# A change to a kernel

A Trainium2 kernel in raw Bass. Each change is traced through the code before it is run; then its result is given, and at the end why.

## The inputs

From the reference program:

~~~python
kernel_name = 'mk_conv_seq_d4_conv_nhwc768_r2_ee526c'
~~~

The reference program's inputs, by name, type and shape:

~~~text
x: float32 [2, 64, 64, 384]
L0_conv_w1: float32 [2, 8, 48, 48]
L0_conv_b1: float32 [2, 8, 48]
L0_conv_w2: float32 [2, 8, 48, 48]
L0_conv_b2: float32 [2, 8, 48]
L1_conv_ln1_g: float32 [384]
L1_conv_ln1_b: float32 [384]
L1_conv_ln2_g: float32 [384]
L1_conv_ln2_b: float32 [384]
L1_conv_w1: float32 [2, 8, 48, 48]
L1_conv_b1: float32 [2, 8, 48]
L1_conv_w2: float32 [2, 8, 48, 48]
L1_conv_b2: float32 [2, 8, 48]
L1_conv_mlp_w1: float32 [384, 1536]
L1_conv_mlp_b1: float32 [1536]
L1_conv_mlp_w2: float32 [1536, 384]
L1_conv_mlp_b2: float32 [384]
L2_conv_w1r: float32 [48, 48]
L2_conv_w1i: float32 [48, 48]
L2_conv_b1: float32 [48, 2]
L2_conv_w2r: float32 [48, 48]
L2_conv_w2i: float32 [48, 48]
L2_conv_b2: float32 [48, 2]
L3_conv_w1: float32 [8, 48, 48, 2]
L3_conv_b1: float32 [8, 48, 2]
L3_conv_w2: float32 [8, 48, 48, 2]
L3_conv_b2: float32 [8, 48, 2]
~~~

## The kernel

This version passes the check below. Parts that the changes do not touch are left out, as marked.

~~~python
from contextlib import ExitStack
import concourse.bass as bass
from concourse import mybir
ALU = mybir.AluOpType
ACT = mybir.ActivationFunctionType
F32 = mybir.dt.float32
F32R = mybir.dt.float32r
P = 128
BATCH, SIDE, CHANNELS = 2, 64, 384
BLOCKS, BLOCK = 8, 48
PAIR = 2 * BLOCK
PAIRS = CHANNELS // PAIR
HALF = SIDE // 2
HIDDEN = 4 * CHANNELS
KC, HC = CHANNELS // P, HIDDEN // P
TOKENS = 4 * P
# ... lines 17 to 25 left out
SPAN = BATCH * HALF
CHAN = 8
CHUNKS = BLOCK // CHAN
ROWCHUNK = 8
ROWCHUNKS = SIDE // ROWCHUNK
# ... lines 31 to 39 stand in the diff
SECOND, BIAS = ROWS, ROWS + PAIR
W_COLS = BIAS + 1
MINUS = W_COLS
# ... lines 43 to 50 stand in the diff
        starts = [sum(sizes[:n]) for n in range(len(sizes))]
        self.groups = list(zip(starts, sizes))
        self.n = len(sizes)
        self.f1_at = [0, 1, 3, 5, 7, 8] if self.full else [0, 1, 3, 4, 6, 7]
        self.f5_at = [2, 3, 4, 5, 6, 7] if self.full else [1, 2, 3, 4, 5, 6]
    def column(self, slot):
# ... lines 57 to 66 stand in the diff
    return LAYER[g // BLOCKS]
def groups_before(g):
    return sum(LAYER[n // BLOCKS].n for n in range(g))
def shrunk_before(g):
    return sum(LAYER[n // BLOCKS].n for n in range(g) if LAYER[n // BLOCKS].shrink)
def buffer_of(unit):
    return unit % 3 if unit < 2 * PAIRS else (unit - 2 * PAIRS) % 3
def uses_before(unit):
    return sum(buffer_of(n) == buffer_of(unit) for n in range(unit))
# ... lines 76 to 82 left out
        body(i, False)
    body(count - 1, True)
def first_of(i):
    return isinstance(i, int) and i == 0
# ... lines 87 to 93 stand in the diff
        def sbr(name, shape):
            return ctx.enter_context(nc.sbuf_tensor(name, shape, F32R))
        def sem(name):
            return ctx.enter_context(nc.semaphore(name))
        after = [nc.dram_tensor(f"after_{n}", (BATCH, SIDE * SIDE, CHANNELS), F32).ap() for n in range(4)]
        layer_in = [x, after[0], after[2], after[3]]
        layer_out = [after[0], after[1], after[3], out]
        const = sb("const", [P, C_COLS])
        lnrow = sb("lnrow", [P, 2, CHANNELS])
        colp = sb("colp", [P, HC + 2 * KC])
# ... lines 104 to 109 stand in the diff
        eps = sb("eps", [P, 1])
        counts = sb("counts", [P, 4])
        w1h = sbr("w1h", [P, KC * HIDDEN])
        xs = [sb("xs0", [P, SIDE, PAIR])]
        with ExitStack() as scope:
            def sb(name, shape, dtype=F32):
                return scope.enter_context(nc.sbuf_tensor(name, shape, dtype))
# ... lines 117 to 123 stand in the diff
            zf = sb("zf", [P, 2, COLS * SIDE])
# ... lines 125 to 131 stand in the diff
                return scope.enter_context(nc.sbuf_tensor(name, shape, dtype))
            om = sb("om", [P, 2, 4, CHANNELS])
            mth = sb("mth", [P, 2, KC, TOKENS], F32R)
            with nc.sbuf_tensor("w1raw", [P, KC * HIDDEN], F32) as w1raw:
                pass
            w1l = sb("w1l", [P, KC * HIDDEN], F32R)
            b2row = sb("b2row", [P, CHANNELS])
            g = sb("g", [P, 2, TOKENS])
            sb("rest", [P, SIDE * PAIR - KC * HIDDEN - CHANNELS - 2 * TOKENS])
            xm = sb("xm", [P, 2, 4, CHANNELS])
            with nc.sbuf_tensor("w2raw", [P, KC * HIDDEN], F32) as w2raw:
                pass
            w2l = sb("w2l", [P, KC * HIDDEN], F32R)
            w2h = sb("w2h", [P, KC * HIDDEN], F32R)
            gl = sb("gl", [P, 4, TOKENS], F32R)
            xh = sb("xh", [P, 2, 4, CHANNELS])
            mt = sb("mt", [P, KC, TOKENS])
            mtl = sb("mtl", [P, 2, KC, TOKENS], F32R)
            gh = sb("gh", [P, 4, TOKENS], F32R)
# ... lines 151 to 168 stand in the diff
        w1_loaded, w1_low = sem("w1_loaded"), sem("w1_low")
        w2_loaded, w2_high, w2_low = sem("w2_loaded"), sem("w2_high"), sem("w2_low")
        m_loaded = [sem("m_loaded0"), sem("m_loaded1")]
        m_stored = [sem("m_stored0"), sem("m_stored1")]
        st2_done, mv2_ready, rs2_step, rstd2_ready = sem("st2_done"), sem("mv2_ready"), sem("rs2_step"), sem("rstd2_ready")
        xh_ready, skip_ready = sem("xh_ready"), sem("skip_ready")
        turned, mt_ready, mt_high, mt_low = sem("turned"), sem("mt_ready"), sem("mt_high"), sem("mt_low")
        mm1_done, g_ready, g_high, g_low = sem("mm1_done"), sem("g_ready"), sem("g_high"), sem("g_low")
        mm2_done, om_ready = sem("mm2_done"), sem("om_ready")
        def basis(col, width=P):
            return const[:, col:col + width]
        ident = basis(C_ID)
        LOADS = 16 * BATCH * PARTS
# ... lines 182 to 188 left out
        def channels(g, k):
            first = g % 2 * BLOCK + k * CHAN
            return xs[buffer_of(g // 2)][:, :, first:first + CHAN].rearrange("p h c -> p c h")
        def tile_view(a, n):
            return a.rearrange("b (n j p) c -> p (b n) j c", p=P, j=4)[:, bass.ds(n, 1)].rearrange("p o j c -> p (o j) c")
        block = ctx.enter_context(nc.Block())
        @block.sync
# ... lines 196 to 203 stand in the diff
                             ).then_inc(x_loaded[buffer_of(unit)], 16)
            def load_unit(unit):
                for part in range(PARTS):
                    for b in range(BATCH):
                        load_rows(unit, b, part)
            def store_unit(unit):
                for part in range(PARTS):
                    sp.wait_ge(res_ready, ROWCHUNKS * (2 * unit + 1) + PART_ROWS // ROWCHUNK * (part + 1))
                    for b in range(BATCH):
                        sp.dma_start(image(layer_out[unit // PAIRS], b, part * PART_ROWS, PART_ROWS, unit),
                                     xs[buffer_of(unit)][b * SIDE:(b + 1) * SIDE,
                                                         part * PART_ROWS:(part + 1) * PART_ROWS, :]
                                     ).then_inc(stored[buffer_of(unit)], 16)
            def wait_stored(unit):
                sp.wait_ge(stored[buffer_of(unit)], LOADS * (uses_before(unit) + 1))
            def split_loads():
                for m in range(WPARTS):
                    if m:
                        sp.wait_ge(wpart_high, m)
                    sp.dma_start(wraw[:, :], w1[m // 2 * P:(m // 2 + 1) * P, m % 2 * WPART:(m % 2 + 1) * WPART]
# ... lines 224 to 231 stand in the diff
                        sp.dma_start(w2raw[:, :].rearrange("p (k n) -> p k n", k=HC),
                                     w2.rearrange("(k p) n -> p k n", p=P)).then_inc(w2_loaded, 16)
                    store_unit(unit)
                    if unit == 2 * PAIRS - 3:
                        wait_stored(unit)
                        sp.dma_start(w1raw[:, :].rearrange("p (k n) -> p k n", k=KC),
                                     w1.rearrange("(k p) n -> p k n", p=P)).then_inc(w1_loaded, 16)
# ... lines 239 to 245 stand in the diff
                wait_stored(2 * PAIRS - 1)
                for r in range(2):
                    sp.dma_start(xm[:, r], tile_view(after[1], r)).then_inc(m_loaded[r], 16)
                sp.dma_start(b2row[:, :], b2.partition_broadcast(P)).then_inc(s_wts, 16)
                def body(i, last):
                    for r in range(2):
                        if last and r == 1:
                            for n in range(2):
                                sp.wait_ge(m_stored[n], 16 * (TILES // 2 - 1))
# ... lines 255 to 257 left out
                        sp.wait_ge(om_ready, 4 * (r + 1) + i * 8)
                        sp.dma_start(tile_view(after[2], 2 * i + r), om[:, r]).then_inc(m_stored[r], 16)
                        if not last:
                            sp.dma_start(xm[:, r], tile_view(after[1], 2 * i + (2 + r))).then_inc(m_loaded[r], 16)
                iterate(sp, TILES // 2, body)
                for r in range(2):
                    sp.wait_ge(m_stored[r], 16 * TILES // 2)
                load_rows(2 * PAIRS, 1, PARTS - 1)
            sp.dma_start(const[:, 0:C_ID], consts[:, 0:C_ID]).then_inc(s_first, 16)
            for n in range(2):
                sp.dma_start(xs[0][n * SIDE:(n + 1) * SIDE, :, 0:BLOCK], image(x, n, 0, SIDE, 0)[:, :, 0:BLOCK]
# ... lines 269 to 292 stand in the diff
        @block.tensor
        def _(pe):
# ... lines 295 to 302 stand in the diff
                    pe.wait_ge(z_ready, n - 1)
                for c in range(CHAN):
                    for a in range(2):
                        mm = pe.matmul(ps[a * SIDE:(a + 1) * SIDE, F1_BANKS[n % 2], c * SPAN:(c + 1) * SPAN],
                                       xn[:, n % RING, c, :], basis(C_D1 + a * SPAN, SPAN), start=True, stop=True)
                mm.then_inc(f1_done, 1)
            def f2(g, t):
                L = layer_of(g)
                if t == 0:
                    pe.wait_ge(z_ready, CHUNKS * (g + 1))
                    if g == 0:
                        pe.wait_ge(s_const, 16)
                        pe.wait_ge(gap_clear, 1)
                start, size = L.groups[t]
                for n in range(size):
                    slot, col = L.column(start + n)
                    for a in range(2):
                        mm = pe.matmul(ps[a * SIDE:a * SIDE + BLOCK, F2_BANK, n * L.kh:(n + 1) * L.kh],
                                       z[:, g % 2, slot, :], basis(col + a * SIDE, L.kh), start=True, stop=True)
                mm.then_inc(f2_done, 1)
            def m1(g, t):
                L = layer_of(g)
# ... lines 325 to 329 left out
                width = L.groups[t][1] * L.kh
                for rows in (slice(0, SIDE), slice(SIDE, ROWS)):
                    mm = pe.matmul(ps[rows, M1_BANK, 0:width], w[unit % 2][0:MIX, g % 2, rows],
                                   zf[0:MIX, n % 2, 0:width], start=True, stop=True)
                mm.then_inc(m1_done, 1)
            def m2(g, t):
                L = layer_of(g)
                n = groups_before(g) + t
                pe.wait_ge(h_ready, n + 1)
                if n >= 1:
                    pe.wait_ge(u_ready, n)
                mix = w[g // 2 % 2]
                start, size = L.groups[t]
                for c in range(size):
                    for a in range(2):
                        col = SECOND + a * BLOCK if start + c < SPAN else (MINUS, SECOND)[a]
                        mm = pe.matmul(ps[a * L.kh:(a + 1) * L.kh, M2_BANK, c * BLOCK:(c + 1) * BLOCK],
# ... lines 347 to 364 stand in the diff
                mm.then_inc(f5_done, 1)
            def f6(g, k):
                n = ROWCHUNKS * g + k
                if k == 0:
# ... lines 369 to 379 stand in the diff
                for k in range(CHUNKS):
                    f1(first, k)
                for g in range(first, last):
                    L = layer_of(g)
                    for t in range(L.n):
# ... lines 385 to 388 left out
                        done, k = rows_at(g, t)
# ... lines 390 to 401 left out
                m1(g, layer_of(g).n - 1)
                for k in range(1, 4):
                    f6(g - 1, k)
                m2(g, layer_of(g).n - 1)
                f6(g - 1, 4)
# ... lines 407 to 413 stand in the diff
                if k == 0:
                    pe.wait_ge(xh_ready, 4 * (r + 1) + i * 8)
                if k >= 2:
                    pe.wait_ge(mt_ready, KC * r + k - 1 + i * (2 * KC))
                for j in range(4):
                    mm = pe.transpose(ps[:, TURN_BANKS[k % 2], j * P:(j + 1) * P],
                                      xh[:, r, j, k * P:(k + 1) * P], ident)
                mm.then_inc(turned, 1)
            def token_mlp():
                def first(r, i, n):
                    if n == 0:
                        pe.wait_ge(mt_low, KC * (r + 1) + i * (2 * KC))
# ... lines 426 to 429 left out
                    for k in range(KC):
                        at = slice(k * HIDDEN + n * P, k * HIDDEN + (n + 1) * P)
                        for m, (a, b) in enumerate([(w1h, mth), (w1h, mtl), (w1l, mth)]):
                            mm = pe.matmul(ps[:, MM1_BANKS[n % 2], :], a[:, at], b[:, r, k, :],
                                           start=k == 0 and m == 0, stop=k == KC - 1 and m == 2)
                    mm.then_inc(mm1_done, 1)
                def second(r, i, n):
# ... lines 437 to 441 left out
                    at = slice(n * CHANNELS, (n + 1) * CHANNELS)
                    for j in range(4):
                        part = slice(j * P, (j + 1) * P)
                        for m, (a, b) in enumerate([(gh, w2h), (gh, w2l), (gl, w2h)]):
                            mm = pe.matmul(ps[:, MM2_BANKS[j], 0:CHANNELS], a[:, n % 4, part], b[:, at],
# ... lines 447 to 469 left out
        @block.scalar
        def _(act):
            def f1(g, k):
                n = CHUNKS * g + k
                act.wait_ge(f1_done, n + 1)
# ... lines 475 to 495 stand in the diff
                act.wait_ge(m1_done, n + 1)
# ... lines 497 to 520 stand in the diff
                    for t in range(L.n):
                        if t:
                            m1(g, t - 1)
                        elif g > first:
# ... lines 525 to 533 stand in the diff
                        if g == 1 and 1 <= t <= WPARTS:
                            split(t - 1)
# ... lines 536 to 545 stand in the diff
                               bias=colp[:, HC + KC + k:HC + KC + k + 1]).then_inc(mt_ready, 1)
            def token_mlp():
                def first(r, i, n):
                    act.wait_ge(mm1_done, HC * r + n + 1 + i * (2 * HC))
                    wait_past(act, g_low, HC * r + n - 1 + i * (2 * HC))
                    act.activation(g[:, n % 2, :], ps[:, MM1_BANKS[n % 2], :], ACT.Gelu,
                                   bias=colp[:, n:n + 1]).then_inc(g_ready, 1)
                    act.wait_ge(g_ready, HC * r + n + 1 + i * (2 * HC))
                    act.activation(gh[:, n % 4, :], g[:, n % 2, :], ACT.Copy).then_inc(g_high, 1)
# ... lines 555 to 563 left out
                for n in range(HC):
                    at = slice(n * CHANNELS, (n + 1) * CHANNELS)
# ... lines 566 to 574 left out
        def _(dve):
            def m2(g, t):
                L = layer_of(g)
                dve.wait_ge(m2_done, groups_before(g) + t + 1)
                start, size = L.groups[t]
                to = u[0:2 * L.kh, g % 2, :, start:start + size]
                data = ps[0:2 * L.kh, M2_BANK, 0:size * BLOCK]
                turned = data.rearrange("p (s c) -> p c s", c=BLOCK)
                if L.shrink:
                    part = clamp[0:2 * L.kh, 0:size * BLOCK]
                    dve.tensor_scalar(part, data, LAMBDA, -LAMBDA, ALU.min, ALU.max).then_inc(clamped, 1)
# ... lines 586 to 593 stand in the diff
                if L.norm and k == 0:
                    dve.wait_ge(sum_ready, CHUNKS * (g - BLOCKS + 1))
                dve.wait_ge(f6_done, n + 1)
# ... lines 597 to 629 stand in the diff
                    dve.wait_ge(wpart_high, WPARTS)
                low, raw, high = (a[:, :].rearrange("p (k n) -> p k n", k=KC)[:, :, n * P:(n + 1) * P]
                                  for a in (w1l, w1raw, w1h))
# ... lines 633 to 642 stand in the diff
                        done, k = rows_at(g, t)
                        if done >= first and k is not None:
                            f6(done, k)
                        if t:
                            m2(g, t - 1)
# ... lines 648 to 654 stand in the diff
                            split_first(L.n * (g - last + 2) + t - 4)
                g = last - 1
                for k in range(1, 4):
                    f6(g - 1, k)
                m2(g, layer_of(g).n - 1)
# ... lines 660 to 683 left out
            def split_second(n):
                dve.wait_ge(w2_high, n + 1)
                at = slice(n * CHANNELS, (n + 1) * CHANNELS)
# ... lines 687 to 720 left out
            dve.memset(ps[HALF:SIDE, F2_BANK, :], 0.0).then_inc(gap_clear, 1)
# ... lines 722 to 725 left out
            dve.memset(ps[HALF:SIDE, F2_BANK, :], 0.0).then_inc(gap_clear, 1)
            spectral(*SEGMENTS[2])
        @block.gpsimd
        def _(pool):
            pool.memset(power[:, :], -0.5).then_inc(rs_step, 1)
# ... lines 731 to 743 stand in the diff
                real = C_SIGN + (2 if gelu else 1)
                pool.tensor_scalar(row[:, :, SECOND:imag], one[:, :, SECOND:imag], const[0:ROWS, real:real + 1], None,
                                   ALU.mult).then_inc(w_ready, 1)
                if gelu:
                    pool.tensor_scalar(row[:, :, imag:BIAS], one[:, :, imag:BIAS],
                                       const[0:ROWS, C_SIGN + 3:C_SIGN + 4], None, ALU.mult).then_inc(w_ready, 1)
                else:
                    pool.tensor_copy(row[:, :, imag:BIAS], one[:, :, imag:BIAS]).then_inc(w_ready, 1)
                pool.tensor_copy(row[:, :, BIAS:W_COLS], one[:, :, BIAS:W_COLS]).then_inc(w_ready, 1)
                pool.tensor_scalar(row[:, :, MINUS:W_ALL], one[:, :, imag:BIAS], const[0:ROWS, C_SIGN + 4:C_SIGN + 5],
                                   None, ALU.mult).then_inc(w_ready, 1)
            def turn(g, k):
                unit = g // 2
                if k == 0:
                    if g == 0:
                        pool.wait_ge(x_first, 16 * BATCH)
                    elif g % 2 == 0 or unit == 0:
                        pool.wait_ge(x_loaded[buffer_of(unit)], LOADS * (uses_before(unit) + 1))
                n = CHUNKS * g + k
                if n >= RING:
                    pool.wait_ge(f1_done, n - RING + 1)
# ... lines 765 to 786 stand in the diff
                with pool.Fori(0, TILES // 2) as i:
                    root2(0, i)
                    root2(1, i)
            def spectral(first, last):
                for g in range(first, last):
                    for k in range(CHUNKS):
                        if layer_of(g).norm:
# ... lines 794 to 807 stand in the diff
            for k in range(ROWCHUNKS):
# ... lines 809 to 814 stand in the diff
def host_constants():
    import numpy as np
    n, f = np.arange(SIDE), 2 * np.pi / SIDE
    half = np.arange(HALF)
    col = np.stack([np.cos(f * np.outer(n, half)), -np.sin(f * np.outer(n, half))], 1)
    col[:, 1, 0] = (-1.0) ** n
    d1 = np.einsum("wak,bd->bwakd", col, np.eye(BATCH)).reshape(P, 2 * SPAN)
# ... lines 822 to 824 left out
    d6 = np.einsum("akw,bd->akbdw", inv, np.eye(BATCH)).reshape(P, P)
    c, s = np.cos(f * np.outer(n, n)), np.sin(f * np.outer(n, n))
    o = np.zeros((SIDE, SIDE))
    d2 = np.block([[c, -s], [s, c]])
    d2a, d2b = np.block([[c, -s], [o, o]]), np.block([[o, o], [c, -s]])
    d5 = np.block([[c, s], [-s, c]])
    d5h = np.concatenate([d5[0:HALF], d5[SIDE:SIDE + HALF], np.zeros((SIDE, P))], 0)
    sign = np.ones((P, 5))
    sign[SIDE:SIDE + BLOCK, 0] = -1
# ... lines 834 to 840 stand in the diff
    t = np.zeros((BLOCKS, ROWS, W_COLS), np.float32)
    for row in range(2):
        rows = slice(row * SIDE, row * SIDE + BLOCK)
        for to in range(2):
            t[:, rows, to * SIDE:to * SIDE + BLOCK] = w1[row ^ to]
            t[:, rows, SECOND + to * BLOCK:SECOND + (to + 1) * BLOCK] = w2[row ^ to]
# ... lines 847 to 852 stand in the diff
    import concourse.bacc as bacc
    from concourse.bass_utils import run_bass_kernel_spmd
    a = {k: np.asarray(t) for k, t in inputs.items()}
    def all_blocks(t):
        return np.broadcast_to(t, (BLOCKS,) + t.shape)
    spectral = np.stack([
# ... lines 859 to 864 left out
        pack_spectral([a["L3_conv_w1"][..., n] for n in range(2)], [a["L3_conv_b1"][..., n] for n in range(2)],
                      [a["L3_conv_w2"][..., n] for n in range(2)], [a["L3_conv_b2"][..., n] for n in range(2)], 1.0)])
    arrays = {
# ... lines 868 to 873 stand in the diff
        "w1": a["L1_conv_mlp_w1"],
        "w2": a["L1_conv_mlp_w2"],
        "b2": a["L1_conv_mlp_b2"],
# ... lines 877 to 884 left out
~~~

## The check

Each version is built for the chip and then run in the instruction-level simulator with its race detector on. The run must end, and the outputs must be finite and agree with the reference within bounds. A version can fail by a data race, a semaphore race, a deadlock, NaN or inf, wrong values, a read of memory that it has not written, or a refusal by the build. The simulator fills memory that was never written with NaN and refuses most reads of bytes that still belong to an earlier tile. The race detector takes semaphore waits and drains, with what follows from them, as order. Queue order serves between TensorE's matmuls and transposes, except in the row-tile case below; on another engine it does not order a compute instruction's write after an earlier compute instruction's read, whatever the distance. It also counts as data races, when nothing orders them, two engines on one PSUM bank and 32-partition quadrant, reads included; two matmuls from different row tiles of one tiling mode into one bank and quadrant; and two Pool instructions in which different Q7 cores both read or both write the same 16 partitions, the cores being counted from each operand's start partition. A wait on an engine's compute instruction covers its earlier compute instructions. Most reads of SBUF or PSUM bytes last written under another tensor's name are refused, padding included.

## Change 1, to the kernel above

~~~diff
--- before.py
+++ after.py
@@ -31,9 +31,10 @@
 PARTS = 4
 PART_ROWS = SIDE // PARTS
 COLS = 8
-RING = 3
-(C_D1, C_ID, C_D2, C_D2A, C_D2B, C_D5, C_D5H, C_D6A, C_D6B) = [P * n for n in range(9)]
-C_SIGN = 9 * P
+RING = CHUNKS
+STATS = PAIRS + 1
+(C_D1, C_ID, C_D2, C_D2A, C_D2B, C_D5, C_D5H, C_D6) = [P * n for n in range(8)]
+C_SIGN = 8 * P
 C_COLS = C_SIGN + 5
 ROWS = ONE_ROW + 1
 MIX = SIDE + BLOCK
@@ -43,8 +44,8 @@
 W_ALL = W_COLS + BLOCK
 W_STEPS = 6
 class Layer:
-    def __init__(self, index, kh, forward, act, shrink, norm):
-        self.index, self.kh, self.forward = index, kh, forward
+    def __init__(self, index, kh, forward, inverse, act, shrink, norm):
+        self.index, self.kh, self.forward, self.inverse = index, kh, forward, inverse
         self.act, self.shrink, self.norm = act, shrink, norm
         self.full = kh == SIDE
         sizes = [6, 8, 8, 8, 8, 8, 8, 6, 6] if self.full else [8] * 8
@@ -57,10 +58,10 @@
         if slot >= SPAN:
             return slot - SPAN, C_D2B
         return slot, C_D2A if slot < BATCH else C_D2
-LAYER = [Layer(0, SIDE, 1.0, ACT.Relu, True, False),
-         Layer(1, HALF, 1.0 / SIDE, ACT.Gelu, False, True),
-         Layer(2, SIDE, 1.0 / SIDE, ACT.Relu, True, False),
-         Layer(3, SIDE, 1.0 / SIDE, ACT.Relu, True, False)]
+LAYER = [Layer(0, SIDE, 1.0, 1.0 / SIDE, ACT.Relu, True, False),
+         Layer(1, HALF, 1.0 / SIDE, 1.0, ACT.Gelu, False, True),
+         Layer(2, SIDE, 1.0 / SIDE, 1.0, ACT.Relu, True, False),
+         Layer(3, SIDE, 1.0 / SIDE, 1.0, ACT.Relu, True, False)]
 SEGMENTS = [(0, BLOCKS), (BLOCKS, 2 * BLOCKS), (2 * BLOCKS, 4 * BLOCKS)]
 UNITS = LAYERS * PAIRS
 def layer_of(g):
@@ -87,7 +88,7 @@
 def wait_past(engine, semaphore, value):
     if not isinstance(value, int) or value > 0:
         engine.wait_ge(semaphore, value)
-def build(nc, x, consts, spectral, ln1, cols, w1, w2, b2, out):
+def build(nc, x, consts, spectral, lncols, ln1, cols, w1, w2, b2, out):
     with ExitStack() as ctx:
         def sb(name, shape):
             return ctx.enter_context(nc.sbuf_tensor(name, shape, F32))
@@ -104,6 +105,8 @@
         stat = sb("stat", [P, 4, 6])
         mv = sb("mv", [P, SIDE, 2])
         rstd = sb("rstd", [P, SIDE])
+        shift = sb("shift", [P, SIDE])
+        lncol = sb("lncol", [P, 2, BLOCKS])
         mv2 = sb("mv2", [P, 2, 4, 2])
         rstd2 = sb("rstd2", [P, 2, 4])
         power = sb("power", [P, 1])
@@ -117,7 +120,7 @@
             xs.extend([sb("xs1", [P, SIDE, PAIR]), sb("xs2", [P, SIDE, PAIR])])
             with nc.sbuf_tensor("wraw", [P, WPART], F32) as wraw:
                 pass
-            st = sb("st", [P, SIDE, PAIRS, 6])
+            st = sb("st", [P, SIDE, STATS, 6])
             xn = sb("xn", [P, RING, CHAN, SIDE])
             z = sb("z", [P, 2, SPAN, BLOCK])
             u = sb("u", [P, 2, BLOCK, SPAN + BATCH])
@@ -125,7 +128,7 @@
             h = sb("h", [P, 2, COLS * SIDE])
             clamp = sb("clamp", [P, COLS * BLOCK])
             v = sb("v", [P, 2, SIDE, BLOCK])
-            wstage = sb("wstage", [P, 2, W_COLS])
+            wstage = sb("wstage", [P, 2, 2, W_COLS])
             w = [sb(f"w{n}", [P, 2, W_ALL]) for n in range(2)]
         with ExitStack() as scope:
             def sb(name, shape, dtype=F32):
@@ -151,18 +154,20 @@
         ps = ctx.enter_context(nc.psum_tensor("ps", [P, 8, 512], F32))
         F1_BANKS, F6_BANKS = (0, 1), (6, 7)
         F2_BANK, M1_BANK, M2_BANK, F5_BANK = 2, 3, 4, 5
+        LAST_BANKS = (F5_BANK, M1_BANK)
         TURN_BANKS, MM1_BANKS, MM2_BANKS = (6, 7), (4, 5), (0, 1, 2, 3)
         s_first, s_const, s_wts = sem("s_first"), sem("s_const"), sem("s_wts")
         x_loaded = [sem(f"x_loaded{n}") for n in range(3)]
         stored = [sem(f"stored{n}") for n in range(3)]
         x_first = sem("x_first")
-        w_loaded, w_ready = sem("w_loaded"), sem("w_ready")
+        w_loaded, w_ready = [sem("w_loaded0"), sem("w_loaded1")], sem("w_ready")
         f1_done, f2_done, m1_done, m2_done = sem("f1_done"), sem("f2_done"), sem("m1_done"), sem("m2_done")
         f5_done, f6_done = sem("f5_done"), sem("f6_done")
         z_ready, zf_ready, h_ready = sem("z_ready"), sem("zf_ready"), sem("h_ready")
         clamped, u_ready, v_ready = sem("clamped"), sem("u_ready"), sem("v_ready")
         res_ready, gap_clear, u_clear = sem("res_ready"), sem("gap_clear"), sem("u_clear")
-        centred, scaled, xn_ready, sum_ready = sem("centred"), sem("scaled"), sem("xn_ready"), sem("sum_ready")
+        centred, xn_ready, rows_ready, sum_ready = sem("centred"), sem("xn_ready"), sem("rows_ready"), sem("sum_ready")
+        gained, zf_part, u_part, col_ready = sem("gained"), sem("zf_part"), sem("u_part"), sem("col_ready")
         xt_ready = sem("xt_ready")
         st_done, mv_ready, rs_step, rstd_ready = sem("st_done"), sem("mv_ready"), sem("rs_step"), sem("rstd_ready")
         wpart_loaded, wpart_high = sem("wpart_loaded"), sem("wpart_high")
@@ -196,8 +201,11 @@
         def _(sp):
             def load_weights(unit):
                 layer, i = unit // PAIRS, unit % PAIRS
-                sp.dma_start(wstage[0:ROWS, :, :],
-                             spectral[layer].rearrange("(g k) p n -> p g k n", k=2)[:, i]).then_inc(w_loaded, 16)
+                if unit >= 2:
+                    sp.wait_ge(w_ready, W_STEPS * (unit - 1))
+                sp.dma_start(wstage[0:ROWS, unit % 2, :, :],
+                             spectral[layer].rearrange("(g k) p n -> p g k n", k=2)[:, i]
+                             ).then_inc(w_loaded[unit % 2], 16)
             def load_rows(unit, b, part):
                 sp.dma_start(xs[buffer_of(unit)][b * SIDE:(b + 1) * SIDE, part * PART_ROWS:(part + 1) * PART_ROWS, :],
                              image(layer_in[unit // PAIRS], b, part * PART_ROWS, PART_ROWS, unit)
@@ -224,8 +232,7 @@
                                  ).then_inc(wpart_loaded, 16)
             def units(first, last):
                 for unit in range(first, last):
-                    if unit + 2 < last:
-                        sp.wait_ge(w_ready, W_STEPS * (unit + 2))
+                    if unit + 2 < UNITS:
                         load_weights(unit + 2)
                     if unit == 2 * PAIRS - 1:
                         sp.wait_ge(f2_done, groups_before(2 * BLOCKS))
@@ -239,7 +246,7 @@
                     elif unit + 3 < last:
                         wait_stored(unit)
                         if unit < PAIRS:
-                            sp.wait_ge(st_done, SIDE * (unit + 1))
+                            sp.wait_ge(st_done, SIDE * (unit + 1 if unit < PAIRS - 1 else STATS))
                         load_unit(unit + 3)
             def token_mlp_moves():
                 wait_stored(2 * PAIRS - 2)
@@ -269,24 +276,21 @@
                              ).then_inc(x_first, 16)
             sp.dma_start(const[:, C_ID:], consts[:, C_ID:]).then_inc(s_const, 16)
             load_weights(0)
+            load_weights(1)
             for n in range(2):
                 sp.dma_start(xs[0][n * SIDE:(n + 1) * SIDE, :, BLOCK:PAIR], image(x, n, 0, SIDE, 0)[:, :, BLOCK:PAIR]
                              ).then_inc(x_loaded[0], 16 * PARTS)
             load_unit(1)
-            sp.wait_ge(w_ready, W_STEPS)
-            load_weights(1)
             load_unit(2)
             sp.dma_start(lnrow[:, :, :], ln1.rearrange("a c -> (a c)").partition_broadcast(P)
                          .rearrange("p (a c) -> p a c", a=2)).then_inc(s_wts, 16)
+            sp.dma_start(lncol[:, :, :], lncols).then_inc(s_wts, 16)
             sp.dma_start(colp[:, :], cols).then_inc(s_wts, 16)
             split_loads()
             units(0, 2 * PAIRS)
             token_mlp_moves()
-            load_weights(2 * PAIRS)
             load_unit(2 * PAIRS + 1)
             load_unit(2 * PAIRS + 2)
-            sp.wait_ge(w_ready, W_STEPS * (2 * PAIRS + 1))
-            load_weights(2 * PAIRS + 1)
             units(2 * PAIRS, 4 * PAIRS)
             for unit in range(4 * PAIRS - 3, 4 * PAIRS):
                 wait_stored(unit)
@@ -295,8 +299,10 @@
             def f1(g, k):
                 L = layer_of(g)
                 n = CHUNKS * g + k
-                if L.norm:
-                    pe.wait_ge(xn_ready, n - CHUNKS * BLOCKS + 1)
+                if L.norm and g == BLOCKS:
+                    pe.wait_ge(rows_ready, SIDE)
+                elif L.norm:
+                    pe.wait_ge(xn_ready, n - CHUNKS * (BLOCKS + 1) + 1)
                 else:
                     pe.wait_ge(xt_ready, n + 1 - (CHUNKS * BLOCKS if L.index > 1 else 0))
                 if n >= 2:
@@ -347,18 +353,18 @@
                                        h[0:ROWS, n % 2, c * L.kh:(c + 1) * L.kh],
                                        mix[0:ROWS, g % 2, col:col + BLOCK], start=True, stop=True)
                 mm.then_inc(m2_done, 1)
-            def f5(g, k):
+            def f5(g, k, bank=F5_BANK, reuse=1):
                 L = layer_of(g)
                 n = CHUNKS * g + k
                 if k == 0:
                     pe.wait_ge(u_ready, groups_before(g + 1))
                     if L.norm and g % BLOCKS < 2:
                         pe.wait_ge(u_clear, 2)
-                if n >= 1:
-                    pe.wait_ge(v_ready, n)
+                if n >= reuse:
+                    pe.wait_ge(v_ready, n + 1 - reuse)
                 for c in range(CHAN):
                     for a in range(2):
-                        mm = pe.matmul(ps[a * SIDE:(a + 1) * SIDE, F5_BANK, c * SIDE:(c + 1) * SIDE],
+                        mm = pe.matmul(ps[a * SIDE:(a + 1) * SIDE, bank, c * SIDE:(c + 1) * SIDE],
                                        u[0:2 * L.kh, g % 2, k * CHAN + c, BATCH * a:BATCH * a + SPAN],
                                        const[0:2 * L.kh, (C_D5 if L.full else C_D5H) + a * SIDE:][:, 0:SIDE],
                                        start=True, stop=True)
@@ -369,11 +375,10 @@
                     pe.wait_ge(v_ready, CHUNKS * (g + 1))
                 if n >= 2:
                     pe.wait_ge(res_ready, n - 1)
-                col = C_D6A if g < BLOCKS else C_D6B
                 rows = slice(k * ROWCHUNK, (k + 1) * ROWCHUNK)
                 for a in range(2):
                     mm = pe.matmul(ps[a * SIDE:(a + 1) * SIDE, F6_BANKS[n % 2], 0:ROWCHUNK * BLOCK],
-                                   basis(col + a * SIDE, SIDE), v[:, g % 2, rows, :].rearrange("p h c -> p (h c)"),
+                                   basis(C_D6 + a * SIDE, SIDE), v[:, g % 2, rows, :].rearrange("p h c -> p (h c)"),
                                    start=True, stop=True)
                 mm.then_inc(f6_done, 1)
             def spectral(first, last):
@@ -407,7 +412,7 @@
                 for k in range(CHUNKS):
                     if k < 3:
                         f6(g - 1, 5 + k)
-                    f5(g, k)
+                    f5(g, k, LAST_BANKS[k % 2], 2)
                 for k in range(ROWCHUNKS):
                     f6(g, k)
             def turn(r, i, k):
@@ -475,21 +480,37 @@
                 act.activation(z[:, g % 2, :, k * CHAN:(k + 1) * CHAN],
                                ps[:, F1_BANKS[n % 2], :].rearrange("p (c s) -> p s c", s=SPAN),
                                ACT.Copy, scale=layer_of(g).forward).then_inc(z_ready, 1)
-            def gain(n):
-                if n == 0:
-                    act.wait_ge(s_wts, 32)
-                act.wait_ge(scaled, n + 1)
-                for c in range(CHAN):
-                    data, channel = xn[:, n % RING, c, :], n * CHAN + c
-                    ins = act.activation(data, data, ACT.Identity, scale=lnrow[:, 0, channel:channel + 1],
-                                         bias=lnrow[:, 1, channel:channel + 1])
-                ins.then_inc(xn_ready, 1)
+            def normalise_row(r):
+                if r == 0:
+                    act.wait_ge(f1_done, CHUNKS * BLOCKS)
+                    act.wait_ge(x_loaded[buffer_of(PAIRS)], LOADS * (uses_before(PAIRS) + 1))
+                if r % ROWCHUNK == 0:
+                    act.wait_ge(rstd_ready, r // ROWCHUNK + 1)
+                act.activation(xn[:, :, :, r], xs[buffer_of(PAIRS)][:, r, 0:BLOCK].rearrange("p (k c) -> p k c", c=CHAN),
+                               ACT.Identity, scale=rstd[:, r:r + 1], bias=shift[:, r:r + 1]).then_inc(rows_ready, 1)
             def f2(g, t):
                 L = layer_of(g)
                 n = groups_before(g) + t
                 act.wait_ge(f2_done, n + 1)
                 width = L.groups[t][1] * L.kh
-                act.activation(zf[0:MIX, n % 2, 0:width], ps[0:MIX, F2_BANK, 0:width], ACT.Copy).then_inc(zf_ready, 1)
+                to, data = zf[0:MIX, n % 2, 0:width], ps[0:MIX, F2_BANK, 0:width]
+                if not L.norm:
+                    act.activation(to, data, ACT.Copy).then_inc(zf_ready, 1)
+                    return
+                block = g - BLOCKS
+                if g == BLOCKS and t == 0:
+                    act.wait_ge(s_wts, 48)
+                    act.wait_ge(col_ready, 1)
+                done = act.activation(to, data, ACT.Identity, scale=lncol[0:MIX, 0, block:block + 1])
+                if t:
+                    done.then_inc(zf_ready, 1)
+                else:
+                    done.then_inc(zf_part, 1)
+                    act.wait_ge(zf_part, block + 1)
+                    step = slice(0, BATCH * L.kh, L.kh)
+                    act.activation(zf[0:BLOCK, n % 2, step], ps[0:BLOCK, F2_BANK, step], ACT.Identity,
+                                   scale=lncol[0:BLOCK, 0, block:block + 1],
+                                   bias=lncol[0:BLOCK, 1, block:block + 1]).then_inc(zf_ready, 1)
             def m1(g, t):
                 L = layer_of(g)
                 n = groups_before(g) + t
@@ -497,24 +518,21 @@
                 width = L.groups[t][1] * L.kh
                 act.activation(h[0:ROWS, n % 2, 0:width], ps[0:ROWS, M1_BANK, 0:width],
                                L.act, bias=w[g // 2 % 2][0:ROWS, g % 2, BIAS:W_COLS]).then_inc(h_ready, 1)
-            def f5(g, k):
+            def f5(g, k, bank=F5_BANK):
                 act.wait_ge(f5_done, CHUNKS * g + k + 1)
                 if k == 0 and g >= 2:
                     act.wait_ge(f6_done, ROWCHUNKS * (g - 1))
                 act.activation(v[:, g % 2, :, k * CHAN:(k + 1) * CHAN],
-                               ps[:, F5_BANK, :].rearrange("p (c h) -> p h c", h=SIDE), ACT.Copy).then_inc(v_ready, 1)
+                               ps[:, bank, :].rearrange("p (c h) -> p h c", h=SIDE), ACT.Copy,
+                               scale=layer_of(g).inverse).then_inc(v_ready, 1)
             def split(m):
                 act.wait_ge(wpart_loaded, 16 * (m + 1))
                 act.activation(w1h[:, m * WPART:(m + 1) * WPART], wraw[:, :], ACT.Copy).then_inc(wpart_high, 1)
             def spectral(first, last):
-                norm = LAYER[first // BLOCKS].norm
-                ahead = 1
-                if norm:
-                    for n in range(ahead):
-                        gain(n)
+                if LAYER[first // BLOCKS].norm:
+                    for r in range(SIDE):
+                        normalise_row(r)
                 for k in range(CHUNKS):
-                    if norm:
-                        gain(k + ahead)
                     f1(first, k)
                 for g in range(first, last):
                     L = layer_of(g)
@@ -525,9 +543,6 @@
                             m1(g - 1, layer_of(g - 1).n - 1)
                         f2(g, t)
                         if t in L.f1_at and g + 1 < last:
-                            n = CHUNKS * (g + 1 - first) + L.f1_at.index(t) + ahead
-                            if norm and n < CHUNKS * (last - first):
-                                gain(n)
                             f1(g + 1, L.f1_at.index(t))
                         if t in L.f5_at and g > first:
                             f5(g - 1, L.f5_at.index(t))
@@ -536,10 +551,10 @@
                 g = last - 1
                 m1(g, layer_of(g).n - 1)
                 for k in range(CHUNKS):
-                    f5(g, k)
+                    f5(g, k, LAST_BANKS[k % 2])
             def turn(r, i, k):
                 if r == 0 and k == 0 and first_of(i):
-                    act.wait_ge(s_wts, 32)
+                    act.wait_ge(s_wts, 48)
                 act.wait_ge(turned, KC * r + k + 1 + i * (2 * KC))
                 act.activation(mt[:, k, :], ps[:, TURN_BANKS[k % 2], :], ACT.Identity,
                                scale=colp[:, HC + k:HC + k + 1],
@@ -586,8 +601,17 @@
                     dve.wait_ge(clamped, shrunk_before(g) + t + 1)
                     dve.tensor_tensor(to, turned, part.rearrange("p (s c) -> p c s", c=BLOCK),
                                       ALU.subtract).then_inc(u_ready, 1)
+                elif t:
+                    dve.tensor_copy(to, turned).then_inc(u_ready, 1)
                 else:
-                    dve.tensor_copy(to, turned).then_inc(u_ready, 1)
+                    block = g - BLOCKS
+                    if block == 0:
+                        dve.wait_ge(s_wts, 48)
+                    dve.tensor_copy(to, turned).then_inc(u_part, 1)
+                    dve.wait_ge(u_part, block + 1)
+                    mean = u[0:1, g % 2, :, 0:BATCH]
+                    offset = lnrow[0:1, 1, block * BLOCK:(block + 1) * BLOCK].unsqueeze(2).to_broadcast([1, BLOCK, BATCH])
+                    dve.scalar_tensor_tensor(mean, offset, float(SIDE), mean, ALU.mult, ALU.add).then_inc(u_ready, 1)
             def f6(g, k):
                 n = ROWCHUNKS * g + k
                 L = layer_of(g)
@@ -597,33 +621,36 @@
                 to = residual(g, k * ROWCHUNK, ROWCHUNK)
                 dve.tensor_tensor(to, ps[:, F6_BANKS[n % 2], 0:ROWCHUNK * BLOCK].rearrange("p (h c) -> p h c", c=BLOCK),
                                   to, ALU.add).then_inc(res_ready, 1)
-                if L.index == 0 and g % 2:
+                last = g >= BLOCKS - 2
+                if L.index == 0 and (g % 2 or last):
                     dve.wait_ge(res_ready, n + 1)
                     if g == 1 and k == 0:
                         dve.wait_ge(wpart_high, WPARTS)
                     for r in range(k * ROWCHUNK, (k + 1) * ROWCHUNK):
-                        dve.bn_stats(st[:, r, g // 2, :], xs[buffer_of(g // 2)][:, r, :]).then_inc(st_done, 1)
+                        data = xs[buffer_of(g // 2)][:, r, :]
+                        if last:
+                            data = data[:, g % 2 * BLOCK:(g % 2 + 1) * BLOCK]
+                        dve.bn_stats(st[:, r, g - PAIRS + 1 if last else g // 2, :], data).then_inc(st_done, 1)
                     if g == BLOCKS - 1:
-                        dve.wait_ge(st_done, (PAIRS - 1) * SIDE + (k + 1) * ROWCHUNK)
+                        dve.wait_ge(st_done, (STATS - 1) * SIDE + (k + 1) * ROWCHUNK)
                         for r in range(k * ROWCHUNK, (k + 1) * ROWCHUNK):
                             dve.bn_aggr(mv[:, r, :], st[:, r].rearrange("p a b -> p (a b)")).then_inc(mv_ready, 1)
             def centre(n):
                 g, k = BLOCKS + n // CHUNKS, n % CHUNKS
                 unit = g // 2
-                if n == 0:
+                if n == CHUNKS:
                     dve.wait_ge(mv_ready, SIDE)
                     dve.wait_ge(rstd_ready, ROWCHUNKS)
-                    dve.wait_ge(f1_done, CHUNKS * BLOCKS)
+                    dve.wait_ge(x_loaded[buffer_of(unit)], LOADS * (uses_before(unit) + 1))
                 if k == 0 and g % 2 == 0:
                     dve.wait_ge(x_loaded[buffer_of(unit)], LOADS * (uses_before(unit) + 1))
-                if n >= RING:
-                    dve.wait_ge(sum_ready, n - RING + 1)
+                dve.wait_ge(sum_ready, n - RING + 1)
                 to = xn[:, n % RING]
                 mean = mv[:, :, 0].unsqueeze(1).to_broadcast([P, CHAN, SIDE])
                 dve.tensor_tensor(to, channels(g, k), mean, ALU.subtract).then_inc(centred, 1)
-                dve.wait_ge(centred, n + 1)
+                dve.wait_ge(centred, n - CHUNKS + 1)
                 dve.tensor_tensor(to, to, rstd[:, :].unsqueeze(1).to_broadcast([P, CHAN, SIDE]),
-                                  ALU.mult).then_inc(scaled, 1)
+                                  ALU.mult).then_inc(xn_ready, 1)
             def split_first(n):
                 if n == 0:
                     dve.wait_ge(w1_loaded, 16)
@@ -633,10 +660,8 @@
                 dve.tensor_tensor(low, raw, high, ALU.subtract).then_inc(w1_low, 1)
             def spectral(first, last):
                 norm = LAYER[first // BLOCKS].norm
-                ahead = 2
                 if norm:
-                    for n in range(CHUNKS + ahead):
-                        centre(n)
+                    centre(CHUNKS)
                 for g in range(first, last):
                     L = layer_of(g)
                     for t in range(L.n):
@@ -648,7 +673,7 @@
                         elif g > first:
                             m2(g - 1, layer_of(g - 1).n - 1)
                         if norm and t in L.f1_at:
-                            n = CHUNKS * (g + 1 - first) + L.f1_at.index(t) + ahead
+                            n = CHUNKS * (g + 1 - first) + L.f1_at.index(t) + 1
                             if n < CHUNKS * (last - first):
                                 centre(n)
                         if norm and 0 <= L.n * (g - last + 2) + t - 4 < HC:
@@ -731,13 +756,13 @@
             pool.memset(eps[:, :], LN_EPS).then_inc(rs_step, 1)
             def weights(unit):
                 gelu = LAYER[unit // PAIRS].act == ACT.Gelu
-                pool.wait_ge(w_loaded, 16 * (unit + 1))
+                pool.wait_ge(w_loaded[unit % 2], 16 * (unit // 2 + 1))
                 if unit >= 2:
                     pool.wait_ge(m2_done, groups_before(2 * unit - 2))
                 n = unit % 2
                 imag = SECOND + BLOCK
-                src, to = wstage[0:MIX], w[n][0:MIX]
-                one, row = wstage[0:ROWS], w[n][0:ROWS]
+                src, to = wstage[0:MIX, n], w[n][0:MIX]
+                one, row = wstage[0:ROWS, n], w[n][0:ROWS]
                 minus = const[0:MIX, C_SIGN:C_SIGN + 1].unsqueeze(1).to_broadcast([MIX, 2, SIDE])
                 pool.tensor_tensor(to[:, :, 0:SIDE], src[:, :, 0:SIDE], minus, ALU.mult).then_inc(w_ready, 1)
                 pool.tensor_copy(to[:, :, SIDE:ROWS], src[:, :, SIDE:ROWS]).then_inc(w_ready, 1)
@@ -765,22 +790,28 @@
                 pool.tensor_copy(xn[:, n % RING], channels(g, k)).then_inc(xt_ready, 1)
             def keep(n):
                 g, k = BLOCKS + n // CHUNKS, n % CHUNKS
-                data = channels(g, k)
+                data, channel = channels(g, k), n * CHAN
                 pool.wait_ge(f1_done, CHUNKS * BLOCKS + n + 1)
+                scale = lnrow[:, 0, channel:channel + CHAN].unsqueeze(2).to_broadcast([P, CHAN, SIDE])
+                pool.tensor_tensor(xn[:, n % RING], xn[:, n % RING], scale, ALU.mult).then_inc(gained, 1)
+                pool.wait_ge(gained, n + 1)
                 pool.tensor_tensor(data, data, xn[:, n % RING], ALU.add).then_inc(sum_ready, 1)
             def root(k):
                 at = slice(k * ROWCHUNK, (k + 1) * ROWCHUNK)
                 pool.wait_ge(mv_ready, (k + 1) * ROWCHUNK)
                 pool.tensor_tensor(rstd[:, at], mv[:, at, 1], eps[:, :].to_broadcast([P, ROWCHUNK]), ALU.add).then_inc(rs_step, 1)
-                pool.wait_ge(rs_step, 3 + k)
-                pool.tensor_tensor(rstd[:, at], rstd[:, at], power[:, :].to_broadcast([P, ROWCHUNK]), ALU.pow).then_inc(rstd_ready, 1)
+                pool.tensor_scalar(shift[:, at], mv[:, at, 0], -1.0, None, ALU.mult).then_inc(rs_step, 1)
+                pool.wait_ge(rs_step, 4 + 3 * k)
+                pool.tensor_tensor(rstd[:, at], rstd[:, at], power[:, :].to_broadcast([P, ROWCHUNK]), ALU.pow).then_inc(rs_step, 1)
+                pool.wait_ge(rs_step, 5 + 3 * k)
+                pool.tensor_tensor(shift[:, at], shift[:, at], rstd[:, at], ALU.mult).then_inc(rstd_ready, 1)
             def token_mlp():
                 def root2(r, i):
                     pool.wait_ge(mv2_ready, 4 * (r + 1) + i * 8)
                     pool.tensor_tensor(rstd2[:, r, :], mv2[:, r, :, 1], eps[:, :].to_broadcast([P, 4]), ALU.add).then_inc(rs2_step, 1)
                     pool.wait_ge(rs2_step, r + 1 + i * 2)
                     pool.tensor_tensor(rstd2[:, r, :], rstd2[:, r, :], power[:, :].to_broadcast([P, 4]), ALU.pow).then_inc(rstd2_ready, 1)
-                    pool.wait_ge(s_wts, 48)
+                    pool.wait_ge(s_wts, 64)
                     pool.wait_ge(xh_ready, 4 * (r + 1) + i * 8)
                     pool.tensor_tensor(xm[:, r], xm[:, r], b2row[:, :].unsqueeze(1).to_broadcast([P, 4, CHANNELS]),
                                        ALU.add).then_inc(skip_ready, 1)
@@ -794,14 +825,15 @@
                             keep(CHUNKS * (g - first) + k)
                         else:
                             turn(g, k)
-                        if k == RING - 1 and g % 2 and g > first + 1 and g + 1 not in (2 * BLOCKS, 4 * BLOCKS):
+                        if k == 2 and g % 2 and g > first + 1 and g + 1 < 4 * BLOCKS:
                             weights((g + 1) // 2)
-                        if k == CHUNKS - 1 and g in (0, 2 * BLOCKS):
-                            if g == 0:
-                                pool.wait_ge(s_const, 16)
-                            weights(g // 2)
-                            weights(g // 2 + 1)
+                    if g == 0:
+                        pool.wait_ge(s_const, 16)
+                        weights(0)
+                        weights(1)
             spectral(*SEGMENTS[0])
+            pool.wait_ge(s_wts, 48)
+            pool.tensor_scalar(lncol[:, 1, :], lncol[:, 1, :], float(SIDE), None, ALU.mult).then_inc(col_ready, 1)
             pool.wait_ge(f5_done, CHUNKS * BLOCKS)
             for n in range(2):
                 pool.memset(u[0:SIDE, n, :, SPAN:], 0.0).then_inc(u_clear, 1)
@@ -809,6 +841,7 @@
                 root(k)
             weights(PAIRS + 1)
             spectral(*SEGMENTS[1])
+            weights(2 * PAIRS + 1)
             token_mlp()
             pool.wait_ge(om_ready, 4 * TILES)
             spectral(*SEGMENTS[2])
@@ -834,7 +867,7 @@
     sign[SIDE:SIDE + BLOCK, 1:3] = -1
     sign[ONE_ROW, 2:4] = 1 / ONE_GELU
     sign[:, 4] = -1
-    return np.concatenate([d1, np.eye(P), d2, d2a, d2b, d5, d5h, d6 / (SIDE * SIDE), d6 / SIDE, sign],
+    return np.concatenate([d1, np.eye(P), d2, d2a, d2b, d5, d5h, d6 / SIDE, sign],
                           1).astype(np.float32)
 def pack_spectral(w1, b1, w2, b2, one):
     import numpy as np
@@ -847,6 +880,13 @@
         t[:, ONE_ROW, SECOND + row * BLOCK:SECOND + (row + 1) * BLOCK] = b2[row]
         t[:, rows, BIAS] = b1[row]
     t[:, ONE_ROW, BIAS] = one
+    return t
+def ln_columns(g, b):
+    import numpy as np
+    t = np.zeros((P, 2, BLOCKS), np.float32)
+    for row in range(2):
+        t[row * SIDE:row * SIDE + BLOCK, 0] = g.reshape(BLOCKS, BLOCK).T
+    t[0:BLOCK, 1] = b.reshape(BLOCKS, BLOCK).T
     return t
 def kernel(**inputs):
     import numpy as np
@@ -868,6 +908,7 @@
         "x": a["x"].reshape(BATCH, SIDE * SIDE, CHANNELS),
         "consts": host_constants(),
         "spectral": spectral,
+        "lncols": ln_columns(a["L1_conv_ln1_g"], a["L1_conv_ln1_b"]),
         "ln1": np.stack([a["L1_conv_ln1_g"], a["L1_conv_ln1_b"]]),
         "cols": np.concatenate([a["L1_conv_mlp_b1"].reshape(HC, P), a["L1_conv_ln2_g"].reshape(KC, P),
                                 a["L1_conv_ln2_b"].reshape(KC, P)]).T,
~~~

### Trace

1. Hunks in order.
- Constants: RING 3→6, STATS = 5, one C_D6 matrix.
- Layer: new `inverse` factor.
- Buffers: `shift`, `lncol`, `st` with 5 entries, `xn` with 6 slots, `wstage` doubled.
- Semaphores: `w_loaded` becomes two; `gained`, `zf_part`, `u_part`, `col_ready`, `rows_ready` are new; LAST_BANKS = (5, 3).
- SP: `load_weights` waits for itself, runs through all units, and `st_done` counts to STATS.
- PE: f1 waits on `rows_ready`; the last f5 alternates banks; f6 uses C_D6.
- ACT: `gain` becomes `normalise_row`; f2 applies the LayerNorm gain and bias; f5 scales.
- DVE: m2 adds a mean offset; statistics are split for g 6 and 7; `centre` runs from n = 6.
- Pool: weights slots, `keep` with gain, `root` with `shift`, weights of units 8 and 9 before the MLP.
- Host: `ln_columns`, scale.

2. Weights. Pool order: 0, 1 after g=0; g=3, 5, 7 give 2, 3, 4; then 5; g=11, 13, 15 give 6, 7, 8; then 9; g=19..29 give 10..15. Every unit appears once. `load_weights(u)` waits `w_ready` at 6(u-1), which is weights(u-2) finished, so wstage slot u%2 is free. weights(8) waits `w_loaded[0]` at 80, the fifth even unit. Each of the two semaphores has at most one DMA in flight, because the next one waits for the consumer. Closed.

3. Do w[0] and w[1] for units 8 and 9 survive the MLP, whose scope reuses the same bytes? First scope, in floats from its base: xs1 0, xs2 6144, st 12288 (64·5·6 = 1920), xn 14208 (6·8·64 = 3072), z 17280 (6144), u 23424 (6336), zf 29760, h 30784, clamp 31808, v 32192 (6144), wstage 38336, then w. MLP scope: om 0, mth 3072, w1l 6144, b2row, g and rest up to 12288, xm 12288, w2raw/w2l 15360 (4608), w2h 19968, gl 24576, xh 26624, mt 29696, mtl 31232, gh 34304 to 36352. The end, 36352, lies below 38336, so wstage and w survive.

4. The same table shows a shift elsewhere. Before the change st was 1536 and xn 1536, so z began at 12288 + 3072 = 15360, exactly where w2raw begins. Now z begins at 17280 and w2raw (15360 to 19968) covers xn from 15360 to 17280 and the first part of z. xn slot s is 14208 + 512s: slot 2 is 15232 to 15744, so the tail of slot 2 and all of slots 3, 4 and 5 lie under w2raw.

5. What guards that DMA? At SP unit 7: `sp.wait_ge(f2_done, groups_before(2 * BLOCKS))`, then `sp.dma_start(w2raw[:, :]...`. That covers every read of z. For xn the last users are Pool: `pool.tensor_tensor(xn[:, n % RING], xn[:, n % RING], scale, ALU.mult)` and the add that reads it, for n = 42..47 at g=15, slots 0..5. So n = 44..47 touch the bytes of w2raw.

6. Does f2_done of the last group imply those keeps? f2(15) waits `z_ready` 96, hence f1(15,5), hence `xn_ready` 42, hence centre(47), which waits `sum_ready` at 47-6+1 = 42. That orders keep(0..41), all of g=14, and none of 42..47. `sum_ready` at 48 is awaited only by DVE in f6(15,0), through `CHUNKS * (g - BLOCKS + 1)`; PE issues f6(15,·) after its last f2. m2 on DVE does not wait for keep.

7. Could SP hold another wait that covers it? At unit 7 it runs `load_weights(9)`, with `w_ready` 48, which is weights(7), done at g=13. Before that `store_unit(6)` waits `res_ready` up to g=13. Pool's weights(8) falls after keep(44) and is not awaited. `store_unit(7)` comes after the w2raw DMA. Nothing orders the DMA write after keep(44..47). Pool also does weights(8) between keep(44) and keep(45), which makes it later still.

8. Remaining places. f5 with LAST_BANKS: f5(last,0) waits only `v_ready` n-1 while bank 5 was last used by index n-1; the f6(g-1,·) issued earlier on PE waited `v_ready` CHUNKS·g = n, so it closes. Bank 3: m2(last) waited for the last `h_ready`, so ACT has finished with M1_BANK. The next segment's m1 follows f6(g,0), which waits for all v.

9. `root`: two memsets, then k=0 adds two, giving 4, then pow gives 5; each later k adds 3. `rs_step` 4+3k and 5+3k agree. `normalise_row` waits for chunk r//8 and for the x unit; the f1_done 48 wait frees xn from Pool's copies and PE's reads. `centre(6)` waits `sum_ready` 1, so slot 0 is free.

10. Statistics: g=1, 3, 5 give 192 increments, g=6 and 7 give 64 each, total 320 = STATS·64; `st_done` at 256+8(k+1) matches. The `s_wts` total before the MLP is three DMAs, 48, then b2row makes 64; the waits match. lncol is scaled by Pool after 48 and ACT waits `col_ready`. In f2 the second ACT write follows `zf_part`. In m2 `offset` and `mean` both start on partition 0, and `u_part` orders the in-place add. No fault found in these.

11. Weighing: the enlarged st and xn push xn under w2raw, while the only wait ahead of that DMA still covers z alone. The missing order holds on any schedule, since no semaphore connects keep(44..47) to SP before the DMA. The forecast is a data race in SBUF between the w2raw load and Pool's last keeps of layer 1; a read of foreign bytes would be a consequence of the same overlap.

Verdict before the run: it fails with a data race (chance of passing: 6 in 100).

### Result

The version failed with a data race.

~~~text
RaceCondition: Single-core race (core 0)
WRITE(w2raw) without proper synchronization with prior op READ(xn) which is Pool instruction #228, but this WRITE is only synchronized with Pool instructions through #222. The current op is SDMA packets on HWDGE queue of SP (qSPDynamicHW) engines 0,1,2,3,4,5,6,7,8,9,10,11,12,13,14,15 (#138 on engine 0).
Prior Instruction I-25308 :  PL TensorTensor wait:S[gained]>=45 out=[dt.float32@xs1_set+64:[[6144, 128], [1, 8], [96, 64]]] in=[dt.float32@xs1_set+64:[[6144, 128], [1, 8], [96, 64]], dt.float32@xn_set+1024:[[3072, 128], [1, 512]]] op=AluOpType.add  update:S[sum_ready]++1
Current Instruction I-242 :  SP DMACopy wait:S[f2_done]>=136 out=[dt.float32@w2raw_set:[[4608, 128], [384, 12], [1, 384]]] in=[dt.float32@in_w2_set:[[384, 128], [49152, 12], [1, 384]]] queue=qSPDynamicHW mode=Copy oob_is_err=True cce_op=AluOpType.bypass single_packet=False ant_dge_precooked=True  update:S[w2_loaded]+=16
~~~

## Trying a fix

Steps 4 to 7 found this: the `w2raw` load, instruction I-242, waits only for `f2_done`, here 136, while Pool instruction #228, the add of `keep(44)`, still reads `xn` at 1024 of 3072, slot 2. The repair must supply `sum_ready` at 48 before that load.

~~~diff
--- before.py
+++ after.py
@@ -237,4 +237,5 @@
                     if unit == 2 * PAIRS - 1:
                         sp.wait_ge(f2_done, groups_before(2 * BLOCKS))
+                        sp.wait_ge(sum_ready, CHUNKS * BLOCKS)
                         sp.dma_start(w2raw[:, :].rearrange("p (k n) -> p k n", k=HC),
                                      w2.rearrange("(k p) n -> p k n", p=P)).then_inc(w2_loaded, 16)
~~~

`sum_ready` reaches 48 with the add of `keep(47)`, so the load follows every `keep`, and through `f1_done` the PE reads too. `f2_done` still covers `z`. Pool needs nothing that SP issues later: weights 8 were requested at unit 6 and weights 9 before this wait, so no deadlock appears. `xm` already follows the stores of unit 7. The remaining risk is a second fault, in values or in left-out lines, that the race hid. Chance of passing: 83 in 100.

The patched version passed the check.

The run confirms that the order of the load after keep(44..47) was what the check lacked; the patched version was not run on a chip. The patch cures the fault: 48 is the count at which keep(47) has finished, the last to use a slot under `w2raw`, so no smaller count would do. It gives up the overlap of this load with Pool's last keeps, and no part of the change. Another wait that follows keep(47) would give the order too, and a layout that keeps `xn` clear of `w2raw` would leave no shared bytes to order, so the word "must" in the try is too strong.

## Why change 1 failed

A load into bytes that an earlier buffer still holds must come after the last read or write of those bytes under the earlier name, whatever the wait already there covers. The rule comes from the message. Before the change `w2raw` lay on `z` alone, for which the f2 wait suffices; `xn` lay under `xm`, which is loaded only after `wait_stored(2 * PAIRS - 1)`.

A chip could be harmed: the Trainium skill's "Trainium Architecture — The Big Picture" says engines run in parallel, ordered only by semaphores, so the load could overwrite gained values before the add (not run).

The trace in hindsight. The forecast was right. Steps 4 to 6 decided it and hold: the recomputed start of `z`, the slots under `w2raw`, and the `sum_ready` count that the last f2 implies. Step 8 leans on left-out lines for where f6(g-1, 0) is issued, since `pe.wait_ge(v_ready, CHUNKS * (g + 1))` stands under `if k == 0`; step 6's word "only" for the `sum_ready` 48 wait likewise covers left-out lines. Step 11's "covers z alone" is loose: the f2 wait also orders keep(0) to keep(41), as step 6 says and as the message's "through #222" bears out. The patched version keeps the whole change and passes, so the simulator reported no fault where steps 2, 3, 8, 9 and 10 found none.

To carry over. When a change resizes buffers in a scope whose bytes a later scope reuses, recompute both layouts, and check that the waits before the later scope's first write to each place cover the last read and write of the bytes now beneath it.
